# A change to a kernel

A Trainium2 kernel in raw Bass. Each change is traced through the code before it is run; then its result is given, and at the end why.

## The inputs

From the reference program:

~~~python
kernel_name = 'mk_adj_preln_d1_adj_r2_1b1718'
_drawn_inputs = setup_inputs
def setup_inputs(seed: int=0):
    np.random.seed(seed)
    _w = jnp.asarray
    def _rec_inputs():
        import jax
        import jax.numpy as jnp
        _gk = jax.random.key(seed)
        x = -0.0001538 + 1 * jax.random.normal(jax.random.fold_in(_gk, 1), (128, 128, 384), jnp.float32)
        _a = jax.random.bernoulli(jax.random.fold_in(_gk, 2), 0.125, (128, 128, 128))
        _a = jnp.logical_or(_a, jnp.swapaxes(_a, -1, -2))
        _a = jnp.logical_or(_a, jnp.eye(128, dtype=bool))
        adj = _a
        return (x, adj)
    x, adj = _rec_inputs()
    def _L0_gnn_setup():
        import jax, jax.numpy as jnp
        import numpy as np
        B, S, H = (4, 1024, 384)
        NUM_HEADS = 6
        HEAD_SIZE = H // NUM_HEADS
        NEG = -9000000000000000.0
        def _heads(x):
            b, s, _ = x.shape
            return x.reshape(b, s, NUM_HEADS, HEAD_SIZE).transpose(0, 2, 1, 3)
        key = jax.random.key(seed)
        ks = jax.random.split(key, 10)
        seq_inputs = jax.random.normal(ks[0], (B, S, H), dtype=jnp.float32)
        gm = jax.random.randint(ks[1], (B, S, S), 0, 2) > 0
        graph_mask = gm | jnp.eye(S, dtype=bool)[None]
        sc = 1.0 / np.sqrt(H)
        Wq = jax.random.normal(ks[2], (H, H), dtype=jnp.float32) * sc
        bq = jnp.zeros((H,), dtype=jnp.float32)
        Wk = jax.random.normal(ks[3], (H, H), dtype=jnp.float32) * sc
        bk = jnp.zeros((H,), dtype=jnp.float32)
        Wv = jax.random.normal(ks[4], (H, H), dtype=jnp.float32) * sc
        bv = jnp.zeros((H,), dtype=jnp.float32)
        Wf = jax.random.normal(ks[5], (H, H), dtype=jnp.float32) * sc
        bf = jnp.zeros((H,), dtype=jnp.float32)
        return {'seq_inputs': seq_inputs, 'Wq': Wq, 'bq': bq, 'Wk': Wk, 'bk': bk, 'Wv': Wv, 'bv': bv, 'Wf': Wf, 'bf': bf, 'graph_mask': graph_mask}
    _L0_gnn_all = _L0_gnn_setup()
    _L0_gnn_in = {k: v for k, v in _L0_gnn_all.items() if k in ('Wq', 'bq', 'Wk', 'bk', 'Wv', 'bv', 'Wf', 'bf')}
    del _L0_gnn_all
    return {'x': x, 'adj': adj, 'L0_gnn_Wq': _L0_gnn_in['Wq'], 'L0_gnn_bq': _L0_gnn_in['bq'], 'L0_gnn_Wk': _L0_gnn_in['Wk'], 'L0_gnn_bk': _L0_gnn_in['bk'], 'L0_gnn_Wv': _L0_gnn_in['Wv'], 'L0_gnn_bv': _L0_gnn_in['bv'], 'L0_gnn_Wf': _L0_gnn_in['Wf'], 'L0_gnn_bf': _L0_gnn_in['bf']}
def setup_inputs(seed=0):
    import zlib
    import numpy as np
    out = dict(_drawn_inputs(seed))
    spreads = {'L0_gnn_bq': (0.0, 0.8),
     'L0_gnn_bk': (0.0, 0.8),
     'L0_gnn_bv': (0.0, 0.1),
     'L0_gnn_bf': (0.0, 0.1)}
    factors = {}
    for name, (base, spread) in spreads.items():
        noise = np.random.default_rng([zlib.crc32(name.encode()), seed]).standard_normal(out[name].shape)
        drawn = base * np.exp(spread * noise) if base else spread * noise
        out[name] = jnp.asarray(drawn.astype(out[name].dtype))
    for name, factor in factors.items():
        out[name] = (out[name] * factor).astype(out[name].dtype)
    return out
~~~

## The kernel

This version passes the check below. Parts that the changes do not touch are left out, as marked.

~~~python
from contextlib import ExitStack
import concourse.bass as bass
from concourse import mybir
F32 = mybir.dt.float32
F16 = mybir.dt.float16
I32 = mybir.dt.int32
U8 = mybir.dt.uint8
ALU = mybir.AluOpType
ACT = mybir.ActivationFunctionType
AX = mybir.AxisListType
GRAPHS, NODES, FEAT = 128, 128, 384
HEADS, HEAD = 6, 64
PAIRS = HEADS // 2
KT = FEAT // 128
# ... lines 15 to 17 left out
RING = 4
# ... lines 19 to 21 left out
LOAD, STATS, NORM, TURN, AHEAD, LATE = 7, 6, 5, 4, 2, 4
# ... lines 23 to 28 left out
def graph_attention(nc, x, adj, Wq, bq, Wk, bk, Wv, bv, Wf, bf, out):
    ctx = ExitStack()
    with ctx:
        def sb(name, shape, dt=F32):
            return ctx.enter_context(nc.sbuf_tensor(name, shape, dt))
        def ps(name, shape):
            return ctx.enter_context(nc.psum_tensor(name, shape, F32))
        def sem(name):
            return ctx.enter_context(nc.semaphore(name))
# ... lines 38 to 55 left out
        unscale = sb("unscale", [128, 2])
# ... lines 57 to 61 left out
        x_in = sb("x_in", [128, RING, 2, FEAT])
        x_res = sb("x_res", [128, RING, 2, FEAT])
# ... lines 64 to 69 left out
        h = sb("h", [128, 2, KT, 2, NODES])
        h_parts = sb("h_parts", [128, 2, 2, KT * 2 * NODES], F16)
        ht = sb("ht", [128, 2, 2, 2 * KT, 2 * NODES], F16)
        q_hi = sb("q_hi", [128, 2, PAIRS, COLS], F16)
        q_lo = sb("q_lo", [128, 2, PAIRS, COLS], F16)
        k_hi = sb("k_hi", [128, 2, PAIRS, COLS], F16)
# ... lines 76 to 85 stand in the diff
        ct_lo = sb("ct_lo", [128, 2, 2, PAIRS, NODES], F16)
        y = sb("y", [128, 2, FEAT])
        ps_s = ps("ps_s", [128, 2, 2, 512])
        ps_qk = ps("ps_qk", [128, 2, COLS])
# ... lines 90 to 108 left out
        x_loaded = [sem(f"x_loaded{r}") for r in range(RING)]
        xr_loaded = [sem(f"xr_loaded{r}") for r in range(RING)]
# ... lines 111 to 115 left out
        h_ready = sem("h_ready")
        h_hi_ready = sem("h_hi_ready")
        h_lo_ready = sem("h_lo_ready")
# ... lines 119 to 122 left out
        v_ps = sem("v_ps")
# ... lines 124 to 130 left out
        inv_ready = sem("inv_ready")
        probs_ready = sem("probs_ready")
        parts_hi = sem("parts_hi")
        parts_lo = sem("parts_lo")
        pool_parts_lo = sem("pool_parts_lo")
        turned = [[sem(f"turned{b}{i}") for i in range(2)] for b in range(2)]
# ... lines 137 to 141 left out
        y_ready = sem("y_ready")
        stored = [sem(f"stored{i}") for i in range(2)]
        def valid(u):
            return not isinstance(u, int) or 0 <= u < DUOS
# ... lines 146 to 152 stand in the diff
                weights(t)
                slot(t, t % RING)
            with eng.Fori(FIRST, LOOP_END - RING + 1, RING) as base:
                for i in range(RING):
                    slot(base + i, i)
            for t in range(LOOP_END, ENDING):
                slot(t, t % RING)
            ending()
        TILE = [(0, 0), (1, 0), (1, 1), (0, 1), (1, 2), (0, 2)]
        x_rows = x.rearrange("g n f -> n g f")
# ... lines 163 to 166 left out
        def _(sp):
            def load_weight(n, w):
                sp.dma_start(w_raw[n][:, :, :], w.rearrange("(k p) n -> p k n", p=128)).then_inc(w_loaded[n], 16)
            def weights(t):
                if t == 2 - LOAD:
                    load_weight("q", Wq)
# ... lines 173 to 192 stand in the diff
                        if static:
                            wait(sp, h_lo_ready, u + 1)
# ... lines 195 to 227 stand in the diff
                    at = 1 - k // 2
                    wait(sp, mask_ready, t)
                    sp.dma_start(adj_in[:, at, :, :], adj_rows[:, bass.ds(2 * t + GROUP, GROUP), :]
                                 ).then_inc(adj_loaded[at], 16)
# ... lines 232 to 251 stand in the diff
                turn(0, 61)
                store(0, 59)
                turn(1, 61)
                store(1, 59)
                load_residual(63)
                turn(0, 62)
                store(0, 60)
# ... lines 259 to 268 left out
            for i in range(2):
                sp.wait_ge(stored[i], 16 * DUOS)
        @block.tensor
        def _(pe):
            mm = nc.tensor.matmul
            def split_product(psum, parts_a, parts_b, inc):
                todo = [(a, b, i) for i in range(KT) for a, b in ((0, 0), (0, 1), (1, 0))]
                for n, (a, b, i) in enumerate(todo):
                    last = mm(psum, parts_a[a](i), parts_b[b](i), start=n == 0, stop=n == len(todo) - 1)
                last.then_inc(*inc)
            def output_bias():
                pe.wait_ge(bv_ready, 1)
                pe.wait_ge(w_loaded["f"], 16)
                for i in range(KT):
                    last = mm(ps_s[:, 0, 0, 0:FEAT], bv_wide[:, i, :], w_raw["f"][:, i, :], start=i == 0, stop=i == KT - 1)
                last.then_inc(ob_ps, 1)
# ... lines 285 to 307 left out
            def score_products(banks, group, cols):
                for pair in range(PAIRS):
                    for n, (a, b) in enumerate(((q_hi, k_hi), (q_hi, k_lo), (q_lo, k_hi))):
                        for odd in range(2):
                            rows = slice(odd * HEAD, (odd + 1) * HEAD)
                            last = mm(banks[:, odd, pair * NODES:(pair + 1) * NODES], a[rows, group, pair, cols],
                                      b[rows, group, pair, cols], start=n == 0, stop=n == 2)
                last.then_inc(scores_ps, 1)
            def context_products(to, i, ku):
                for pair in range(PAIRS):
                    at = slice(pair * NODES, (pair + 1) * NODES)
                    for n, (a, b) in enumerate(((v_hi, 0), (v_lo, 0), (v_hi, HEADS))):
                        for odd in range(2):
# ... lines 321 to 327 stand in the diff
                def qk_tile(i):
                    if not valid(t + AHEAD):
                        return
                    tile = 3 * (k % 2) + i
                    wn, pair = "qk"[TILE[tile][0]], TILE[tile][1]
                    group, at = 1 - k // 2, slice(pair * 128, (pair + 1) * 128)
# ... lines 334 to 344 left out
                def values(i):
# ... lines 346 to 351 left out
                    else:
                        wait(pe, y_ready, 2 * (t - LATE - 1) + 1 + i)
# ... lines 354 to 365 left out
                def scores_of_group():
# ... lines 367 to 379 left out
                    wait(pe, y_ready, 2 * (t - LATE) + 2)
                    score_products(ps_m, k // 2, slice(3 * NODES, 4 * NODES))
                def contexts(d):
                    u, ku = t - 3 + d, (k - 3 + d) % RING
# ... lines 384 to 387 left out
                    for i in range(2):
                        wait(pe, turned[ku % 2][i], 8 * (u - ku % 2) + 16)
                        last = context_products(ps_s[:, d, i, :], i, ku)
                    last.then_inc(ct_ps, 1)
# ... lines 392 to 413 left out
            def ending():
                def value(i, u):
                    if u == 62:
                        wait(pe, y_ready, 2 * 57 + 1 + i)
# ... lines 418 to 425 left out
                def context(i, u, to):
                    wait(pe, turned[u % 2][i], 8 * (u - u % 2) + 16)
                    last = context_products(to, i, u % RING)
                    if i == 1 or u == 63:
                        last.then_inc(ct_ps, 1)
# ... lines 431 to 440 left out
                wait(pe, y_ready, 2 * 58 + 2)
# ... lines 442 to 458 left out
                for i in range(2):
                    wait(pe, y_ready, 2 * 59 + 1 + i)
# ... lines 461 to 463 left out
                for i in range(2):
                    wait(pe, y_ready, 2 * 60 + 1 + i)
                    projection(i, 62, ps_s[:, 0, i, :])
                    context(i, 63, ps_s[:, 1, i, :])
                for i in range(2):
                    wait(pe, y_ready, 2 * 61 + 1 + i)
# ... lines 470 to 473 left out
        def _(act):
# ... lines 475 to 486 left out
            def slot(t, k):
                static = isinstance(t, int)
                def qk_upper(i):
                    if not valid(t + AHEAD):
                        return
                    which, pair = TILE[3 * (k % 2) + i]
                    wait(act, qk_ps, 3 * (t + AHEAD) + i + 1)
                    if k % 2 == 0 and i == 0:
                        wait(act, scores_ps, 2 * t)
                    if static and t == -AHEAD and i == 0:
                        wait(act, unscale_ready, 2)
                    activation((q_hi, k_hi)[which][:, 1 - k // 2, pair, :], ps_qk[:, (k + i) % 2, :], ACT.Identity,
                               bias=qk_bias[:, which, pair:pair + 1]).then_inc(qk_hi_ready, 1)
                def v_upper(i):
                    if not valid(t):
                        return
# ... lines 503 to 516 stand in the diff
                    u = t - 4 + d
                    if not valid(u):
                        return
                    wait(act, ct_ps, u + 1)
# ... lines 521 to 534 stand in the diff
                    if not valid(u):
                        return
                    if i == 0:
                        wait(act, norm_ready, u + 1)
                        wait(act, h_lo_ready, u - 1)
                    last = activation(h[:, b, :, i, :], x_in[:, r, i, :].rearrange("p (a n) -> p a n", a=KT), ACT.Relu,
                                      bias=shift[:, b, i, 1:2], scale=rstd[:, b, i, 1:2])
                    if i == 1:
                        last.then_inc(h_ready, 1)
                def upper_h():
                    u, b = t + NORM, (k + NORM) % 2
                    if not valid(u):
                        return
                    wait(act, h_ready, u + 1)
                    wait(act, h_turned[b], 8 * (u - b))
                    activation(h_parts[:, b, 0, :], h[:, b, :, :, :].rearrange("p a g n -> p (a g n)"), ACT.Copy
                               ).then_inc(h_hi_ready, 1)
                if static and t == -1:
                    qk_upper(0)
                    qk_upper(1)
                    upper_weight("v")
                    qk_upper(2)
                    norm(0)
                    norm(1)
# ... lines 559 to 585 stand in the diff
                    wait(act, proj_ps, 2 * u - 2)
                    activation(ct_hi[:, u % 2, :, :, :].rearrange("p g a n -> p g (a n)"), to[:, :, 0:FEAT], ACT.Copy
                               ).then_inc(ct_hi_ready, 1)
                def last_upper_context(i):
                    wait(act, ct_ps, 64 + i)
                    wait(act, proj_ps, 2 * 61 + 2)
                    activation(ct_hi[:, 1, i, :, :].rearrange("p a n -> p (a n)"), ps_s[:, 1, i, 0:FEAT], ACT.Copy
                               ).then_inc(ct_hi_ready, 1)
# ... lines 594 to 611 stand in the diff
                exponentials(1, 61)
                upper_probs(0, 61)
                exponentials(0, 62)
                upper_context(59, ps_s[:, 1, :, :])
                v_upper(0, 63)
                v_upper(1, 63)
# ... lines 618 to 632 left out
        def _(dve):
            tt = nc.vector.tensor_tensor
            scalar = nc.vector.tensor_scalar
            def low_weights(names):
                for n in names:
                    i = "qkvf".index(n)
                    dve.wait_ge(w_hi_ready, i + 1)
                    nc.vector.scalar_tensor_tensor(out=w_lo[n][:, :, :], in0=w_raw[n][:, :, :],
                                                   scalar=w_scale[:, i:i + 1], in1=w_hi[n][:, :, :],
                                                   op0=ALU.mult, op1=ALU.subtract).then_inc(w_lo_ready, 1)
# ... lines 643 to 647 left out
            def largest_of_bias():
# ... lines 649 to 653 left out
                tt(largest[:, 0:2], largest[:, 0:2], largest_bias[:, :], ALU.max).then_inc(largest_ready, 1)
            def common_power(c, steps):
                dve.wait_ge(largest_ps, c + 1)
                nc.vector.tensor_reduce(overall[:, c:c + 1], ps_s[0:2, c, 1, 0:128], AX.X, ALU.max).then_inc(scale_step, 1)
# ... lines 658 to 665 left out
            def scales(c, steps):
                at = slice(2 * c, 2 * c + 2)
                dve.wait_ge(power_ps, c + 1)
                nc.vector.reciprocal(inverse[:, at], ps_s[:, c, 1, 128:130]).then_inc(scale_step, 1)
# ... lines 670 to 672 left out
            def scales_qk():
                scales(0, 3)
                dve.wait_ge(scale_ready, 1)
                tt(qk_bias[:, :, :], ps_s[:, 1, 0, 0:2 * KT].rearrange("p (a k) -> p a k", a=2),
                   w_scale[:, 0:2].unsqueeze(2).to_broadcast([128, 2, PAIRS]), ALU.mult).then_inc(unscale_ready, 1)
# ... lines 678 to 680 left out
            def scales_vf():
                scales(1, 8)
                dve.wait_ge(scale_step, 13)
                tt(unscale[:, 1:2], step_of[:, 2:3], step_of[:, 3:4], ALU.mult).then_inc(unscale_ready, 1)
            def output_bias():
                dve.wait_ge(ob_ps, 1)
                dve.wait_ge(bf_loaded, 16)
                tt(out_bias[:, :], ps_s[:, 0, 0, 0:FEAT], bf_rows[:, :], ALU.add).then_inc(ob_ready, 1)
# ... lines 689 to 699 left out
            def slot(t, k):
                static = isinstance(t, int)
                def residual(i):
                    u = t - LATE
                    if not valid(u):
                        return
                    wait(dve, proj_ps, 2 * u + 1 + i)
                    if i == 0:
                        wait(dve, xb_ready, u + 1)
                    wait(dve, stored[i], 16 * u)
                    nc.vector.scalar_tensor_tensor(out=y[:, i, :], in0=ps_m[:, i, 0:FEAT], scalar=unscale[:, 1:2],
                                                   in1=x_res[:, k, i, :], op0=ALU.mult, op1=ALU.add
                                                   ).then_inc(y_ready, 1)
                def qk_lower(i):
                    if not valid(t + AHEAD):
                        return
                    which, pair = TILE[3 * (k % 2) + i]
                    wait(dve, qk_hi_ready, 3 * (t + AHEAD) + i + 1)
                    upper = (q_hi, k_hi)[which][:, 1 - k // 2, pair, :]
                    lower = (q_lo, k_lo)[which][:, 1 - k // 2, pair, :]
# ... lines 720 to 753 stand in the diff
                def spread_done():
                    if valid(t + STATS):
                        wait(dve, bn_done, 2 * (t + STATS) + 2)
                def mean_and_variance():
                    if not valid(t + STATS):
                        return
                    b = (k + STATS) % 2
                    for i in range(2):
                        nc.vector.bn_aggr(moments[:, b, i, :], stats[:, b, i, :]).then_inc(moments_ready, 1)
                def lower_context(d):
                    u = t - 4 + d
                    if not valid(u):
                        return
# ... lines 767 to 785 stand in the diff
                    qk_lower(1)
                    largest_of("f")
                    qk_lower(2)
                    spread()
                    spread_done()
                    mean_and_variance()
                    return
                if static and t == -1:
# ... lines 794 to 796 left out
                    spread()
                    spread_done()
                    mean_and_variance()
                    qk_lower(1)
                    low_weights("v")
                    qk_lower(2)
# ... lines 803 to 866 stand in the diff
                       ct_hi[:, u % 2, :, :, :].rearrange("p g a n -> p g (a n)"), ALU.subtract).then_inc(ct_lo_ready, 1)
                def last_lower_context(i):
                    wait(dve, ct_hi_ready, 64 + i)
                    tt(ct_lo[:, 1, i, :, :].rearrange("p a n -> p (a n)"), ps_s[:, 1, i, 0:FEAT],
                       ct_hi[:, 1, i, :, :].rearrange("p a n -> p (a n)"), ALU.subtract).then_inc(ct_lo_ready, 1)
                def lower_v(i, u):
                    wait(dve, v_hi_ready, 2 * u + 1 + i)
# ... lines 874 to 880 stand in the diff
                    wait(dve, xb_ready, u + 1)
                    if u < IN_PLACE:
                        wait(dve, stored[i], 16 * u)
                    nc.vector.scalar_tensor_tensor(out=x_res[:, u % RING, i, :] if u >= IN_PLACE else y[:, i, :],
                                                   in0=product[:, 0:FEAT], scalar=unscale[:, 1:2],
# ... lines 886 to 891 stand in the diff
                residual(0, 58, ps_qk[:, 0, :])
                residual(1, 58, ps_qk[:, 1, :])
                masked_scores(0, 62, ps_s[:, 0, :, :])
                maxima(0, 62)
                masked_scores(1, 62, ps_s[:, 1, :, :])
                reciprocals(1, 61)
# ... lines 898 to 930 left out
        def _(pool):
# ... lines 932 to 945 left out
            def slot(t, k):
                static = isinstance(t, int)
                def factors():
# ... lines 949 to 951 left out
                    wait(pool, h_ready, u - 1)
# ... lines 953 to 973 left out
                def lower_h(u, b):
# ... lines 975 to 977 left out
                    nc.gpsimd.tensor_tensor(h_parts[:, b, 1, :], h[:, b, :, :, :].rearrange("p a g n -> p (a g n)"),
                                            h_parts[:, b, 0, :], ALU.subtract).then_inc(h_lo_ready, 1)
                def biased_x():
                    u, r = t - 2, (k - 2) % RING
                    if not valid(u):
# ... lines 983 to 999 stand in the diff
                    lower_h(0, 0)
# ... lines 1001 to 1013 stand in the diff
                    wait(pool, adj_loaded[u % RING // 2], 4 * (u - u % RING) + 16)
                    wait(pool, masked, 2 * u)
                    nc.gpsimd.tensor_scalar(mask[:, :, :], adj_in[:, u % RING // 2, :, :], -NEG, NEG, ALU.mult, ALU.add
# ... lines 1017 to 1031 stand in the diff
                mask_of_group(62)
                biased_x(60)
                normalised(0, 61)
                biased_x(61)
                normalised(1, 61)
                lower_probs(0, 61)
# ... lines 1038 to 1062 left out
~~~

## The check

Each version is built for the chip and then run in the instruction-level simulator with its race detector on. The run must end, and the outputs must be finite and agree with the reference within bounds. A version can fail by a data race, a semaphore race, a deadlock, NaN or inf, wrong values, a read of memory that it has not written, or a refusal by the build. The simulator fills memory that was never written with NaN and refuses most reads of bytes that still belong to an earlier tile. The race detector takes semaphore waits and drains, with what follows from them, as order. Queue order serves between TensorE's matmuls and transposes, except in the row-tile case below; on another engine it does not order a compute instruction's write after an earlier compute instruction's read, whatever the distance. It also counts as data races, when nothing orders them, two engines on one PSUM bank and 32-partition quadrant, reads included; two matmuls from different row tiles of one tiling mode into one bank and quadrant; and two Pool instructions in which different Q7 cores both read or both write the same 16 partitions, the cores being counted from each operand's start partition. A wait on an engine's compute instruction covers its earlier compute instructions. Most reads of SBUF or PSUM bytes last written under another tensor's name are refused, padding included.

## Change 1, to the kernel above

~~~diff
--- before.py
+++ after.py
@@ -76,10 +76,10 @@
         k_lo = sb("k_lo", [128, 2, PAIRS, COLS], F16)
         v_hi = sb("v_hi", [128, RING, 2, FEAT], F16)
         v_lo = sb("v_lo", [128, RING, 2, FEAT], F16)
-        s = sb("s", [128, 2, 2, HEADS, NODES])
-        neg_max = sb("neg_max", [128, 2, 2, HEADS])
-        sums = sb("sums", [128, 2, 2, HEADS])
-        inv_sums = sb("inv_sums", [128, 2, 2, HEADS])
+        s = sb("s", [128, 3, 2, HEADS, NODES])
+        neg_max = sb("neg_max", [128, RING, 2, HEADS])
+        sums = sb("sums", [128, RING, 2, HEADS])
+        inv_sums = sb("inv_sums", [128, RING, 2, HEADS])
         parts = sb("parts", [128, 2, 2, 2, HEADS * NODES], F16)
         pt = sb("pt", [128, 3, 2, 2 * HEADS, NODES], F16)
         ct_hi = sb("ct_hi", [128, 2, 2, PAIRS, NODES], F16)
@@ -146,7 +146,7 @@
         def wait(eng, semaphore, value):
             if not isinstance(value, int) or value > 0:
                 eng.wait_ge(semaphore, value)
-        def turned_buffer(k):
+        def buffer(k):
             return 0 if k % 2 == 0 else 1 + k // 2
         def slots(eng, slot, ending, weights=lambda t: None):
             for t in range(-LOAD, FIRST):
@@ -173,20 +173,18 @@
                     load_weight("k", Wk)
             def slot(t, k):
                 static = isinstance(t, int)
-                def load_x():
-                    if not valid(t + LOAD):
-                        return
+                def load_x(i, semaphore, value):
                     u, r = t + LOAD, (k + LOAD) % RING
-                    if static and t < RING:
-                        wait(sp, h_ready, u - RING + 1)
-                    else:
-                        wait(sp, h_lo_ready, t + TURN + 1)
-                    sp.dma_start(x_in[:, r, :, :], x_rows[:, bass.ds(2 * u, 2), :]).then_inc(x_loaded[r], 16)
-                def load_residual():
+                    if valid(u):
+                        wait(sp, semaphore, value)
+                        sp.dma_start(x_in[:, r, i, :], x_rows[:, bass.ds(2 * u + i, 1), :].rearrange("n g f -> n (g f)")
+                                     ).then_inc(x_loaded[r], 16)
+                def load_residual(i, semaphore, value):
                     u, r = t - 1, (k - 1) % RING
                     if valid(u):
-                        wait(sp, v_ps, 2 * t + 2)
-                        sp.dma_start(x_res[:, r, :, :], x_rows[:, bass.ds(2 * u, 2), :]).then_inc(xr_loaded[r], 16)
+                        wait(sp, semaphore, value)
+                        sp.dma_start(x_res[:, r, i, :], x_rows[:, bass.ds(2 * u + i, 1), :].rearrange("n g f -> n (g f)")
+                                     ).then_inc(xr_loaded[r], 16)
                 def turn_h():
                     u, b = t + TURN, (k + TURN) % 2
                     if valid(u):
@@ -195,33 +193,54 @@
                             wait(sp, v_ps, 2 * t + 2)
                         sp.dma_start_transpose(ht[:, k // 2, k % 2, :, :].rearrange("p a (g n) -> p (a g) n", g=2),
                                                h_parts[:, b, :, :].rearrange("p a n -> p (a n)")).then_inc(h_turned[b], 16)
-                def store(i):
+                def store(i, semaphore, value):
                     u = t - LATE
                     if valid(u):
-                        if k % 2 == 1:
-                            wait(sp, parts_lo, 2 * (t - 1) + 1 + i)
-                        else:
-                            wait(sp, y_ready, 2 * u + 1 + i)
+                        wait(sp, semaphore, value)
                         sp.dma_start(out_rows[:, bass.ds(2 * u + i, 1), :].rearrange("n g f -> n (g f)"), y[:, i, :]
                                      ).then_inc(stored[i], 16)
                 def turn(i):
-                    u, b = t - 1, (k - 1) % 2
+                    u, b, ku = t - 2, k % 2, (k - 2) % RING
                     if valid(u):
                         if static:
                             wait(sp, parts_lo, 2 * u + 1 + i)
-                        sp.dma_start_transpose(pt[:, turned_buffer((k - 1) % RING), i, :, :],
-                                               parts[:, b, i, :, :].rearrange("p a n -> p (a n)")).then_inc(turned[b][i], 16)
-                if not static or t != 1 - TURN:
-                    load_x()
-                load_residual()
-                turn_h()
-                for i in range(2):
-                    store(i)
-                    turn(i)
+                        sp.dma_start_transpose(pt[:, buffer(ku), i, :, :], parts[:, b, i, :, :].rearrange("p a n -> p (a n)")
+                                               ).then_inc(turned[b][i], 16)
+                if static and t < RING:
+                    if t != 1 - TURN:
+                        for i in range(2):
+                            load_x(i, h_ready, t + LOAD - RING + 1)
+                    for i in range(2):
+                        load_residual(i, v_ps, 2 * t + 2)
+                    turn_h()
+                    for i in range(2):
+                        store(i, y_ready, 2 * (t - LATE) + 1 + i)
+                        turn(i)
+                elif k % 2 == 0:
+                    load_x(0, parts_lo, 2 * (t - 2) + 1)
+                    turn(0)
+                    load_x(1, h_lo_ready, t + TURN + 1)
+                    load_residual(0, v_ps, 2 * t + 2)
+                    turn_h()
+                    load_residual(1, parts_lo, 2 * (t - 2) + 2)
+                    turn(1)
+                    for i in range(2):
+                        store(i, y_ready, 2 * (t - LATE) + 1 + i)
+                else:
+                    load_x(0, h_lo_ready, t + TURN + 1)
+                    load_residual(0, v_ps, 2 * t + 2)
+                    turn_h()
+                    store(0, y_ready, 2 * (t - LATE) + 1)
+                    turn(0)
+                    store(1, parts_lo, 2 * (t - 2) + 2)
+                    turn(1)
+                    load_x(1, h_lo_ready, t + TURN + 1)
+                    load_residual(1, v_ps, 2 * t + 2)
                 if static and t == 1 - TURN:
                     load_weight("v", Wv)
                     load_weight("f", Wf)
-                    load_x()
+                    for i in range(2):
+                        load_x(i, h_ready, t + LOAD - RING + 1)
                     sp.dma_start(bf_rows[:, :], bf.rearrange("(a n) -> a n", a=1).to_broadcast([128, FEAT])
                                  ).then_inc(bf_loaded, 16)
                 if k % 2 == 0 and valid(t + 2) and (not static or t >= -2):
@@ -232,20 +251,23 @@
             def ending():
                 def load_residual(u):
                     wait(sp, y_ready, 2 * (u - RING) + 2)
-                    sp.dma_start(x_res[:, u % RING, :, :], x_rows[:, 2 * u:2 * u + 2, :]).then_inc(xr_loaded[u % RING], 16)
+                    for i in range(2):
+                        sp.dma_start(x_res[:, u % RING, i, :], x_rows[:, 2 * u + i, :]).then_inc(xr_loaded[u % RING], 16)
                 def turn(i, u):
                     if u == 61:
                         wait(sp, pool_parts_lo, 1 + i)
                     else:
-                        wait(sp, parts_lo, 2 * u - 1 + i)
+                        wait(sp, parts_lo, 2 * u + 1 + i if u == 60 else 2 * u - 1 + i)
                     wait(sp, ct_ps, u - 1 if u % 2 == 0 else u - RING + 1)
-                    sp.dma_start_transpose(pt[:, turned_buffer(u % RING), i, :, :],
+                    sp.dma_start_transpose(pt[:, buffer(u % RING), i, :, :],
                                            parts[:, u % 2, i, :, :].rearrange("p a n -> p (a n)")).then_inc(turned[u % 2][i], 16)
                 def store(i, u):
                     wait(sp, y_ready, 2 * u + 1 + i)
                     sp.dma_start(out_rows[:, 2 * u + i, :], x_res[:, u % RING, i, :] if u >= IN_PLACE else y[:, i, :]
                                  ).then_inc(stored[i], 16)
                 load_residual(61)
+                turn(0, 60)
+                turn(1, 60)
                 store(0, 58)
                 store(1, 58)
                 load_residual(62)
@@ -321,7 +343,7 @@
                             rows = slice(odd * HEAD, (odd + 1) * HEAD)
                             f = (2 * pair + odd) * HEAD
                             last = mm(to[rows, at], a[:, ku, i, f:f + HEAD],
-                                      pt[:, turned_buffer(ku), i, b + odd * PAIRS + pair, :], start=n == 0, stop=n == 2)
+                                      pt[:, buffer(ku), i, b + odd * PAIRS + pair, :], start=n == 0, stop=n == 2)
                 return last
             def slot(t, k):
                 static = isinstance(t, int)
@@ -503,14 +525,14 @@
                     wait(act, v_ps, 2 * t + 1 + i)
                     wait(act, ct_ps, t - RING + 1)
                     activation(v_hi[:, k, i, :], ps_m[:, i, 0:FEAT], ACT.Copy).then_inc(v_hi_ready, 1)
-                def exponentials(i, odd, u=t - 1, b=(k - 1) % 2):
+                def exponentials(i, u, ku, odd):
                     if not valid(u):
                         return
                     if odd == 0:
                         wait(act, max_ready, 2 * u + 1 + i)
                     for hd in range(odd * PAIRS, (odd + 1) * PAIRS):
-                        last = activation(s[:, b, i, hd, :], s[:, b, i, hd, :], ACT.Exp,
-                                          bias=neg_max[:, b, i, hd:hd + 1], accum_out=sums[:, b, i, hd:hd + 1])
+                        last = activation(s[:, buffer(ku), i, hd, :], s[:, buffer(ku), i, hd, :], ACT.Exp,
+                                          bias=neg_max[:, ku, i, hd:hd + 1], accum_out=sums[:, ku, i, hd:hd + 1])
                     if odd == 1:
                         last.then_inc(exp_done, 1)
                 def upper_context(d):
@@ -521,14 +543,13 @@
                     wait(act, proj_ps, 2 * u - 2)
                     activation(ct_hi[:, 1 - d, :, :, :].rearrange("p g a n -> p g (a n)"), ps_s[:, d, :, 0:FEAT],
                                ACT.Copy).then_inc(ct_hi_ready, 1)
-                def upper_probs(i):
-                    u = t - 1
+                def upper_probs(i, u, ku):
                     if not valid(u):
                         return
                     wait(act, probs_ready, 2 * u + 1 + i)
-                    b = (k - 1) % 2
+                    b = ku % 2
                     wait(act, turned[b][i], 8 * (u - b))
-                    activation(parts[:, (k - 1) % 2, i, 0, :], s[:, (k - 1) % 2, i, :, :].rearrange("p h n -> p (h n)"),
+                    activation(parts[:, b, i, 0, :], s[:, buffer(ku), i, :, :].rearrange("p h n -> p (h n)"),
                                ACT.Copy).then_inc(parts_hi, 1)
                 def norm(i):
                     u, r, b = t + NORM, (k + NORM) % RING, (k + NORM) % 2
@@ -559,27 +580,39 @@
                     upper_h()
                     upper_weight("f")
                     return
+                last, older = (k - 1) % RING, (k - 2) % RING
                 if k % 2 == 1:
+                    exponentials(1, t - 2, older, 0)
+                    exponentials(1, t - 2, older, 1)
                     upper_context(0)
                     upper_context(1)
-                exponentials(0, 0)
-                qk_upper(0)
-                exponentials(0, 1)
-                v_upper(0)
-                v_upper(1)
-                exponentials(1, 0)
-                qk_upper(1)
-                exponentials(1, 1)
-                upper_probs(0)
-                if k % 2 == 1:
+                    upper_probs(0, t - 2, older)
+                    exponentials(0, t - 1, last, 0)
+                    qk_upper(0)
+                    exponentials(0, t - 1, last, 1)
+                    v_upper(0)
+                    v_upper(1)
+                    exponentials(1, t - 1, last, 0)
+                    qk_upper(1)
+                    exponentials(1, t - 1, last, 1)
+                    upper_probs(1, t - 2, older)
+                    upper_probs(0, t - 1, last)
                     norm(0)
                     qk_upper(2)
+                    norm(1)
+                    upper_h()
                 else:
+                    qk_upper(0)
+                    upper_probs(1, t - 2, older)
+                    v_upper(0)
+                    v_upper(1)
+                    exponentials(0, t - 1, last, 0)
+                    qk_upper(1)
+                    exponentials(0, t - 1, last, 1)
+                    norm(0)
                     qk_upper(2)
-                    norm(0)
-                upper_probs(1)
-                norm(1)
-                upper_h()
+                    norm(1)
+                    upper_h()
             def ending():
                 def upper_context(u, to):
                     wait(act, ct_ps, u + 1)
@@ -594,18 +627,19 @@
                 def exponentials(i, u):
                     wait(act, max_ready, 2 * u + 1 + i)
                     for hd in range(HEADS):
-                        last = activation(s[:, u % 2, i, hd, :], s[:, u % 2, i, hd, :], ACT.Exp,
-                                          bias=neg_max[:, u % 2, i, hd:hd + 1], accum_out=sums[:, u % 2, i, hd:hd + 1])
+                        last = activation(s[:, buffer(u % RING), i, hd, :], s[:, buffer(u % RING), i, hd, :], ACT.Exp,
+                                          bias=neg_max[:, u % RING, i, hd:hd + 1], accum_out=sums[:, u % RING, i, hd:hd + 1])
                     last.then_inc(exp_done, 1)
                 def upper_probs(i, u):
                     wait(act, probs_ready, 2 * u + 1 + i)
                     wait(act, turned[u % 2][i], 8 * (u - u % 2))
-                    activation(parts[:, u % 2, i, 0, :], s[:, u % 2, i, :, :].rearrange("p h n -> p (h n)"), ACT.Copy
+                    activation(parts[:, u % 2, i, 0, :], s[:, buffer(u % RING), i, :, :].rearrange("p h n -> p (h n)"), ACT.Copy
                                ).then_inc(parts_hi, 1)
                 def v_upper(i, u):
                     wait(act, v_ps, 2 * u + 1 + i)
                     wait(act, ct_ps, u - RING + 1)
                     activation(v_hi[:, u % RING, i, :], ps_m[:, i, 0:FEAT], ACT.Copy).then_inc(v_hi_ready, 1)
+                upper_probs(1, 60)
                 exponentials(0, 61)
                 v_upper(0, 62)
                 v_upper(1, 62)
@@ -720,34 +754,35 @@
                     nc.vector.scalar_tensor_tensor(out=lower, in0=ps_qk[:, (k + i) % 2, :],
                                                    scalar=qk_bias[:, which, pair:pair + 1], in1=upper,
                                                    op0=ALU.add, op1=ALU.subtract).then_inc(qk_out, 1)
-                def reciprocals(i, u=t - 1, b=(k - 1) % 2):
+                def reciprocals(i, u, ku):
                     if not valid(u):
                         return
                     wait(dve, exp_done, 2 * u + 1 + i)
-                    nc.vector.reciprocal(inv_sums[:, b, i, :], sums[:, b, i, :]).then_inc(inv_ready, 1)
-                def masked_scores(i, u, b):
+                    nc.vector.reciprocal(inv_sums[:, ku, i, :], sums[:, ku, i, :]).then_inc(inv_ready, 1)
+                def masked_scores(i, u, ku):
                     if not valid(u):
                         return
                     wait(dve, scores_ps, 2 * u + 1 + i)
                     wait(dve, mask_ready, u + 1)
-                    wait(dve, parts_lo, 2 * u - 3 + i)
+                    b = ku % 2
+                    wait(dve, parts_lo, (2 * u - 3 if b == 0 else 2 * u - 7) + i)
                     banks = ps_s[:, i, :, :] if b == 0 else (ps_qk, ps_m)[i]
                     nc.vector.scalar_tensor_tensor(
-                        out=s[:, b, i, :, :], in0=banks[:, :, 0:PAIRS * NODES], scalar=unscale[:, 0:1],
+                        out=s[:, buffer(ku), i, :, :], in0=banks[:, :, 0:PAIRS * NODES], scalar=unscale[:, 0:1],
                         in1=mask[:, 2 * b + i:2 * b + i + 1, :].to_broadcast([128, HEADS, NODES]),
                         op0=ALU.mult, op1=ALU.add).then_inc(masked, 1)
-                def maxima(i, u, b):
+                def maxima(i, u, ku):
                     if not valid(u):
                         return
                     wait(dve, masked, 2 * u + 1 + i)
-                    nc.vector.tensor_reduce(neg_max[:, b, i, :], s[:, b, i, :, :], AX.X, ALU.max,
+                    nc.vector.tensor_reduce(neg_max[:, ku, i, :], s[:, buffer(ku), i, :, :], AX.X, ALU.max,
                                             negate=True).then_inc(max_ready, 1)
                 def spread():
                     u = t + STATS
                     if not valid(u):
                         return
                     r = (k + STATS) % RING
-                    wait(dve, x_loaded[r], 4 * (u - r) + 16)
+                    wait(dve, x_loaded[r], 8 * (u - r) + 32)
                     wait(dve, norm_ready, u - 1)
                     for i in range(2):
                         nc.vector.bn_stats(stats[:, r % 2, i, :], x_in[:, r, i, :]).then_inc(bn_done, 1)
@@ -767,19 +802,18 @@
                     wait(dve, ct_hi_ready, u + 1)
                     tt(ct_lo[:, 1 - d, :, :, :].rearrange("p g a n -> p g (a n)"), ps_s[:, d, :, 0:FEAT],
                        ct_hi[:, 1 - d, :, :, :].rearrange("p g a n -> p g (a n)"), ALU.subtract).then_inc(ct_lo_ready, 1)
-                def lower_probs(i):
-                    u = t - 1
+                def lower_probs(i, u, ku):
                     if not valid(u):
                         return
                     wait(dve, parts_hi, 2 * u + 1 + i)
-                    tt(parts[:, (k - 1) % 2, i, 1, :], s[:, (k - 1) % 2, i, :, :].rearrange("p h n -> p (h n)"),
-                       parts[:, (k - 1) % 2, i, 0, :],
-                       ALU.subtract).then_inc(parts_lo, 1)
+                    tt(parts[:, ku % 2, i, 1, :], s[:, buffer(ku), i, :, :].rearrange("p h n -> p (h n)"),
+                       parts[:, ku % 2, i, 0, :], ALU.subtract).then_inc(parts_lo, 1)
                 def lower_v(i):
                     if not valid(t):
                         return
                     wait(dve, v_hi_ready, 2 * t + 1 + i)
                     tt(v_lo[:, k, i, :], ps_m[:, i, 0:FEAT], v_hi[:, k, i, :], ALU.subtract).then_inc(v_ready, 1)
+                last, older = (k - 1) % RING, (k - 2) % RING
                 if static and t == -2:
                     qk_lower(0)
                     largest_of("v")
@@ -803,64 +837,61 @@
                     output_bias()
                     return
                 if k % 2 == 1:
-                    for i in range(2):
-                        masked_scores(i, t - 1, 0)
-                    for i in range(2):
-                        masked_scores(i, t, 1)
-                    maxima(0, t - 1, 0)
+                    masked_scores(0, t - 1, last)
+                    masked_scores(1, t - 1, last)
+                    masked_scores(0, t, k)
+                    reciprocals(1, t - 2, older)
+                    masked_scores(1, t, k)
+                    maxima(0, t - 1, last)
                     lower_context(0)
                     lower_context(1)
-                    maxima(1, t - 1, 0)
+                    maxima(1, t - 1, last)
+                    reciprocals(0, t - 1, last)
                     qk_lower(0)
-                    reciprocals(0)
                     lower_v(0)
                     lower_v(1)
+                    lower_probs(0, t - 2, older)
+                    residual(0)
+                    reciprocals(1, t - 1, last)
+                    qk_lower(1)
                     spread()
                     spread_done()
-                    residual(0)
+                    residual(1)
                     mean_and_variance()
-                    qk_lower(1)
-                    residual(1)
-                    reciprocals(1)
-                    lower_probs(0)
-                    maxima(0, t, 1)
+                    lower_probs(1, t - 2, older)
+                    lower_probs(0, t - 1, last)
                     qk_lower(2)
-                    lower_probs(1)
+                    maxima(0, t, k)
                 else:
-                    maxima(1, t - 1, 1)
                     qk_lower(0)
-                    reciprocals(0)
                     lower_v(0)
+                    lower_probs(1, t - 2, older)
                     lower_v(1)
                     spread()
+                    reciprocals(0, t - 1, last)
                     spread_done()
                     qk_lower(1)
                     mean_and_variance()
-                    reciprocals(1)
-                    lower_probs(0)
+                    maxima(1, t - 1, last)
                     qk_lower(2)
                     residual(0)
-                    lower_probs(1)
                     residual(1)
             def ending():
                 def masked_scores(i, u, banks):
                     wait(dve, scores_ps, 2 * u + 1 + i)
                     wait(dve, mask_ready, u + 1)
-                    if u == 63:
-                        wait(dve, pool_parts_lo, 1 + i)
-                    else:
-                        wait(dve, parts_lo, 2 * u - 3 + i)
+                    wait(dve, parts_lo, (2 * u - 3 if u == 62 else 2 * u - 7) + i)
                     nc.vector.scalar_tensor_tensor(
-                        out=s[:, u % 2, i, :, :], in0=banks[:, :, 0:PAIRS * NODES], scalar=unscale[:, 0:1],
+                        out=s[:, buffer(u % RING), i, :, :], in0=banks[:, :, 0:PAIRS * NODES], scalar=unscale[:, 0:1],
                         in1=mask[:, u % 2 * 2 + i:u % 2 * 2 + i + 1, :].to_broadcast([128, HEADS, NODES]),
                         op0=ALU.mult, op1=ALU.add).then_inc(masked, 1)
                 def maxima(i, u):
                     wait(dve, masked, 2 * u + 1 + i)
-                    nc.vector.tensor_reduce(neg_max[:, u % 2, i, :], s[:, u % 2, i, :, :], AX.X, ALU.max,
+                    nc.vector.tensor_reduce(neg_max[:, u % RING, i, :], s[:, buffer(u % RING), i, :, :], AX.X, ALU.max,
                                             negate=True).then_inc(max_ready, 1)
                 def reciprocals(i, u):
                     wait(dve, exp_done, 2 * u + 1 + i)
-                    nc.vector.reciprocal(inv_sums[:, u % 2, i, :], sums[:, u % 2, i, :]).then_inc(inv_ready, 1)
+                    nc.vector.reciprocal(inv_sums[:, u % RING, i, :], sums[:, u % RING, i, :]).then_inc(inv_ready, 1)
                 def lower_context(u, to):
                     wait(dve, ct_hi_ready, u + 1)
                     tt(ct_lo[:, u % 2, :, :, :].rearrange("p g a n -> p g (a n)"), to[:, :, 0:FEAT],
@@ -874,7 +905,7 @@
                     tt(v_lo[:, u % RING, i, :], ps_m[:, i, 0:FEAT], v_hi[:, u % RING, i, :], ALU.subtract).then_inc(v_ready, 1)
                 def lower_probs(i, u):
                     wait(dve, parts_hi, 2 * u + 1 + i)
-                    tt(parts[:, u % 2, i, 1, :], s[:, u % 2, i, :, :].rearrange("p h n -> p (h n)"), parts[:, u % 2, i, 0, :],
+                    tt(parts[:, u % 2, i, 1, :], s[:, buffer(u % RING), i, :, :].rearrange("p h n -> p (h n)"), parts[:, u % 2, i, 0, :],
                        ALU.subtract).then_inc(parts_lo, 1)
                 def residual(i, u, product):
                     wait(dve, proj_ps, 2 * u + 1 + i)
@@ -886,6 +917,7 @@
                                                    in1=x_res[:, u % RING, i, :], op0=ALU.mult, op1=ALU.add
                                                    ).then_inc(y_ready, 1)
                 maxima(1, 61)
+                lower_probs(1, 60)
                 lower_v(0, 62)
                 reciprocals(0, 61)
                 lower_v(1, 62)
@@ -983,17 +1015,16 @@
                         return
                     if static and u == 0:
                         pool.wait_ge(ob_ready, 1)
-                    wait(pool, xr_loaded[r], 4 * (u - r) + 16)
+                    wait(pool, xr_loaded[r], 8 * (u - r) + 32)
                     nc.gpsimd.tensor_tensor(x_res[:, r, :, :], x_res[:, r, :, :],
                                             out_bias[:, :].unsqueeze(1).to_broadcast([128, 2, FEAT]), ALU.add
                                             ).then_inc(xb_ready, 1)
-                def normalised(i):
-                    u, b = t - 1, (k - 1) % 2
+                def normalised(i, u, ku):
                     if not valid(u):
                         return
                     wait(pool, inv_ready, 2 * u + 1 + i)
-                    nc.gpsimd.tensor_tensor(s[:, b, i, :, :], s[:, b, i, :, :],
-                                            inv_sums[:, b, i, :].unsqueeze(2).to_broadcast([128, HEADS, NODES]),
+                    nc.gpsimd.tensor_tensor(s[:, buffer(ku), i, :, :], s[:, buffer(ku), i, :, :],
+                                            inv_sums[:, ku, i, :].unsqueeze(2).to_broadcast([128, HEADS, NODES]),
                                             ALU.mult).then_inc(probs_ready, 1)
                 if static and t == -1 - TURN:
                     factors()
@@ -1001,13 +1032,17 @@
                     return
                 if static and t < -1:
                     lower_h(t + TURN + 1, (k + TURN + 1) % 2)
-                biased_x()
                 if not static or t >= 0:
                     lower_h(t + TURN, (k + TURN) % 2)
-                normalised(0)
-                if k % 2 == 0:
+                biased_x()
+                last, older = (k - 1) % RING, (k - 2) % RING
+                if k % 2 == 1:
+                    normalised(1, t - 2, older)
+                    normalised(0, t - 1, last)
+                    normalised(1, t - 1, last)
+                else:
                     mask_of_group()
-                normalised(1)
+                    normalised(0, t - 1, last)
                 factors()
             def ending():
                 def mask_of_group(u):
@@ -1017,15 +1052,15 @@
                                             ).then_inc(mask_ready, 2)
                 def normalised(i, u):
                     wait(pool, inv_ready, 2 * u + 1 + i)
-                    nc.gpsimd.tensor_tensor(s[:, u % 2, i, :, :], s[:, u % 2, i, :, :],
-                                            inv_sums[:, u % 2, i, :].unsqueeze(2).to_broadcast([128, HEADS, NODES]),
+                    nc.gpsimd.tensor_tensor(s[:, buffer(u % RING), i, :, :], s[:, buffer(u % RING), i, :, :],
+                                            inv_sums[:, u % RING, i, :].unsqueeze(2).to_broadcast([128, HEADS, NODES]),
                                             ALU.mult).then_inc(probs_ready, 1)
                 def lower_probs(i, u):
                     wait(pool, parts_hi, 2 * u + 1 + i)
-                    nc.gpsimd.tensor_tensor(parts[:, u % 2, i, 1, :], s[:, u % 2, i, :, :].rearrange("p h n -> p (h n)"),
+                    nc.gpsimd.tensor_tensor(parts[:, u % 2, i, 1, :], s[:, buffer(u % RING), i, :, :].rearrange("p h n -> p (h n)"),
                                             parts[:, u % 2, i, 0, :], ALU.subtract).then_inc(pool_parts_lo, 1)
                 def biased_x(u):
-                    wait(pool, xr_loaded[u % RING], 4 * (u - u % RING) + 16)
+                    wait(pool, xr_loaded[u % RING], 8 * (u - u % RING) + 32)
                     nc.gpsimd.tensor_tensor(x_res[:, u % RING, :, :], x_res[:, u % RING, :, :],
                                             out_bias[:, :].unsqueeze(1).to_broadcast([128, 2, FEAT]), ALU.add
                                             ).then_inc(xb_ready, 1)
~~~

### Trace

1. Hunks in order.
- `s` becomes 3 deep; `neg_max`, `sums` and `inv_sums` become RING deep. `turned_buffer` is renamed `buffer` (0 for even duos, 1 or 2 for odd).
- SP `load_x` and `load_residual` are split into halves with chosen waits; `turn` handles duo t-2 instead of t-1; the SP order now depends on parity.
- SP ending: residual halves, new `turn(0,60)` and `turn(1,60)`, parts_lo value.
- PE: renamed index only.
- Act: exponentials, `upper_probs` and the slot order change; the ending adds `upper_probs(1, 60)`.
- DVE: `s` reuse waits, x_loaded value, slot order, ending `lower_probs(1, 60)`; the pool_parts_lo wait for duo 63 goes.
- Pool: xr_loaded value, slot order, indices.

2. Counts on the counting semaphores. Each must be met in (duo, i) order.
- masked: odd slots give (0,t-1),(1,t-1),(0,t),(1,t). In order.
- max_ready: odd (0,t-1),(1,t-1),(0,t); even (1,t-1). At t=5: (0,4),(1,4),(0,5); t=6: (1,5). In order.
- exp_done, inv_ready and probs_ready: odd (1,t-2),(0,t-1),(1,t-1); even (0,t-1). At t=6: (0,5); t=7: (1,5),(0,6),(1,6). In order.
- parts_hi and parts_lo: odd (0,t-2),(1,t-2),(0,t-1); even (1,t-2). t=7: (0,5),(1,5),(0,6); t=8: (1,6). `2 * u + 1 + i` fits all of them.

3. x_loaded: two DMAs of 16 per duo and ring slot. Duo 5, r=1: 8*4+32=64, which is two rounds of 32. Two DMAs share a semaphore, but the wait asks for the full sum of both and the next round is held back (step 4), so no partial count passes. xr_loaded is the same.

4. Does `load_x(0, parts_lo, 2 * (t - 2) + 1)` free x_in of duo t+3? Its readers are the bn_stats of DVE slot t-3 and Act `norm` of slot t-2. The count comes from `lower_probs(0, t-2)` in DVE slot t-1, which waited parts_hi from Act slot t-1, after that norm. Covered, along with the old x_loaded wait. The other halves wait h_lo_ready t+5, which follows h_ready t+5. The static form waits h_ready t+4: at t=-3 duo 4 replaces duo 0 and needs 1. Correct.

5. x_res of duo t-5 is replaced in slot t. Its last reader is `residual` in DVE slot t-1. The even half 1 waits parts_lo 2(t-2)+2, a DVE instruction of slot t, later than that residual. The other halves wait v_ps 2t+2. One printed PE branch waits y_ready 2(t-5)+1+i before values; the other branch's condition is left out. The scores of the odd duo's graph 1 lie in ps_m, so an odd value product can follow only a masked_scores read of slot t, again after residual. The changed order keeps residual in slot t-1 ahead of both.

6. In the dynamic loop, is `turn` without its own wait ordered?
- Even t: parts_lo 2(t-2)+1 directly precedes turn(0), and 2(t-2)+2 precedes turn(1).
- Odd t: turn(0) follows `store(0, y_ready, 2 * (t - LATE) + 1)`. DVE runs `lower_probs(0, t - 2, older)` before `residual(0)`, so that count covers it. turn(1) follows parts_lo 2(t-2)+2.
- `store(1, parts_lo, ...)` needs y[:,1]: DVE runs residual(1) before lower_probs(1, t-2). A wait on an engine's compute instruction covers its earlier compute instructions. Covered.
- turn_h: both parities meet h_lo_ready t+5 and v_ps 2t+2 first.

7. pt reuse. The bank index d matches upper_context only if contexts runs in even slots, for duos t-3 and t-2. Even turn at t overwrites buffer 0, last read for duo t-4 in PE slot t-2. DVE slot t-1 has lower_context(1), which waited ct_hi_ready t-3 behind ct_ps, before lower_probs(0, t-2). The SP wait covers it. Odd duos reuse a buffer after four duos; longer margin.

8. `s` reuse. Even duo u overwrites u-2, last read by lower_probs, count 2(u-2)+1+i = 2u-3+i. Odd overwrites u-4, count 2u-7+i. Both match, and the producing instructions stand in earlier DVE slots, so DVE does not block itself: duo 6 is masked in slot 7, lower_probs(1,4) ran in slot 6.

9. Small tensors, four deep. neg_max[u] is rewritten after reciprocals(u-4) saw exp_done. sums[u] is rewritten by Act after max_ready of u, later on DVE than reciprocals(u-4). inv_sums[u] is rewritten after lower_probs(u-4), which saw parts_hi, behind probs_ready. All ordered by waits.

10. parts reuse. Act waits turned[b][i] at 8*(u-b). Duo 6: 48, that is duos 0, 2, 4. The last was turned in SP slot 6, and Act asks in slot 7. DVE writes the lower half after parts_hi.

11. Does any slot form a cycle? Odd t: DVE masks t-1, then (0,t); `reciprocals(1, t-2)` waits Act's first exponentials, which needs maxima(1,t-2) of DVE slot t-1. Act upper_context needs contexts of PE slot t-1, which need turns of SP slot t-1, whose parts_lo comes from DVE slot t-1, and PSUM freed by masked(·,t-1), first on DVE here. `upper_probs(0,t-2)` needs Pool slot t-1. reciprocals(1,t-1) needs exponentials after qk_upper(1), which does not need the later residual(1).
Even t: Act upper_probs(1,t-2) needs normalised(1,t-2) of Pool slot t-1, and DVE puts lower_probs(1,t-2) after lower_v(0), which Act serves afterwards in the same order. spread at t+1 needs load_x of SP slot t; SP's waits there ask counts of slot t or earlier. biased_x (duo t-2) needs SP slot t-1 only. No cycle found; some PE waits are left out.

12. Ending. After slot 61 the parts_lo count is 121; the new lower_probs(1,60) gives 122. `turn(0,60)` and `turn(1,60)` ask 121 and 122 and ct_ps 59, reached by PE slot 60 (duo 58). Act runs upper_probs(1,60) first, Pool having normalised it in slot 61. Duo 61 goes through pool_parts_lo; duo 62 asks 2*62-1=123, correct. Masking 62 asks 121+i (duo 60). Masking 63 asks 119+i, duo 59, which last held buffer(3)=2, while Pool reads duo 61 in buffer 1; the removed pool wait is not needed. turned[1] before parts of 63: 8*62=496, 31 duos of 16. Correct.

13. Legality and space. Halves have shape [128, 384] on both sides, the same form as the stores. `s` grows 6144 B per partition. The printed large tensors sum to 144384 B; with weights raw, upper and lower (about 36864 B) near 181 KB, under about 208 KiB, though small ones are left out. All transposing DMAs still issue from SP, one stream.

14. Weighing: no fault found. The riskiest access is the odd-slot `turn(0)` behind y_ready, closed by lower_probs(0, t-2) standing before residual(0) on DVE; next is x_in half 0 behind parts_lo, closed in step 4. Remaining risk is in left-out PE waits. The forecast is a pass.

Verdict before the run: it passes the check (chance of passing: 84 in 100).

### Result

The version passed the check. It also gave the right result on a Trainium2 chip.

## Why change 1 passed

A near version deadlocked:

~~~text
DeadlockException: Deadlock detected!
simulate(): machine quiescent with 51 timeline(s) still parked — deadlock:
  core 0 I-3262: parked on SemWait { wait: SyncWait { sync_type: semaphore, id: 157, ant_name: Some("turned01"), wait_mode: sem_ge_imm, wait_value: Some(480), wait_reg: None }, receive_overhead_ns: 29 }
  core 0 I-3279: parked on Devic
~~~

From that version to this one:

~~~diff
--- before.py
+++ after.py
@@ -211,6 +211,6 @@
                         for i in range(2):
                             load_x(i, h_ready, t + LOAD - RING + 1)
-                    load_residual(0, h_lo_ready, t + TURN + 1)
-                    load_residual(1, v_ps, 2 * t + 2)
+                    for i in range(2):
+                        load_residual(i, v_ps, 2 * t + 2)
                     turn_h()
                     for i in range(2):
@@ -220,16 +220,15 @@
                     load_x(0, parts_lo, 2 * (t - 2) + 1)
                     turn(0)
-                    load_residual(0, h_lo_ready, t + TURN + 1)
-                    load_residual(1, v_ps, 2 * t + 2)
+                    load_x(1, h_lo_ready, t + TURN + 1)
+                    load_residual(0, v_ps, 2 * t + 2)
                     turn_h()
-                    load_x(1, parts_lo, 2 * (t - 2) + 2)
+                    load_residual(1, parts_lo, 2 * (t - 2) + 2)
                     turn(1)
                     for i in range(2):
                         store(i, y_ready, 2 * (t - LATE) + 1 + i)
                 else:
-                    load_residual(0, h_lo_ready, t + TURN + 1)
-                    load_residual(1, v_ps, 2 * t + 2)
+                    load_x(0, h_lo_ready, t + TURN + 1)
+                    load_residual(0, v_ps, 2 * t + 2)
                     turn_h()
-                    load_x(0, h_lo_ready, t + TURN + 1)
                     store(0, y_ready, 2 * (t - LATE) + 1)
                     turn(0)
@@ -237,4 +236,5 @@
                     turn(1)
                     load_x(1, h_lo_ready, t + TURN + 1)
+                    load_residual(1, v_ps, 2 * t + 2)
                 if static and t == 1 - TURN:
                     load_weight("v", Wv)
@@ -856,6 +856,6 @@
                     qk_lower(1)
                     spread()
+                    spread_done()
                     residual(1)
-                    spread_done()
                     mean_and_variance()
                     lower_probs(1, t - 2, older)
@@ -869,8 +869,8 @@
                     lower_v(1)
                     spread()
+                    reciprocals(0, t - 1, last)
                     spread_done()
+                    qk_lower(1)
                     mean_and_variance()
-                    reciprocals(0, t - 1, last)
-                    qk_lower(1)
                     maxima(1, t - 1, last)
                     qk_lower(2)
~~~

The easiest place to break was the set of SP waits in the last slots. `h_lo_ready` gains 1 per duo from `lower_h`. With 128 graphs in duos 0 to 63 it stops at 64. A wait for `t + TURN + 1` is therefore reachable only up to t=59.

In the new code `load_x` uses that value in the slots from RING on, and it waits inside `if valid(u):` with u = t + 7, so its last use is t=56, asking 61. `turn_h` asks the same value, `u + 1` with u = t + 4, in static slots; its last valid slot is t=59, asking 64, which is just reached. `load_residual`, valid for u = t - 1, uses `v_ps` 2t+2 or `parts_lo` 2(t-2)+2. At t=60 these ask 122 and 118, both reachable.

The near version put `load_residual(0, h_lo_ready, t + TURN + 1)` between `turn(0)` and `turn(1)` of the even slot. At t=60 it is valid for duo 59 and asks 65, which never comes. `turn(1)` of duo 58 stands behind it, so `turned[0][1]` stays at 29 × 16 = 464. The message shows a wait on turned01 for 480, exactly one turn short. That waiter is PE for the context of duo 58 (8 × 58 + 16); the message does not name it. The rule, a wait above a semaphore's final total never ends, comes from the code's counts. The message shows the deadlock.

The trace in hindsight. The forecast was right. Steps 6, 8 and 12 carry most of it: the turns' cover, the reuse of `s` and the ending counts recount correctly. Step 11 says Act serves `lower_probs(1, t-2)` and `lower_v(0)` "in the same order". That is false: Act runs `upper_probs(1, t - 2, older)` before `v_upper(0)`, while DVE runs `lower_v(0)` first. No cycle follows, since `upper_probs` waits on `probs_ready` and `turned` counts of earlier slots, and `v_upper` waits on `v_ps` and `ct_ps`.

The search in step 11 was for cycles only. Step 4 named `h_lo_ready` t+5 without testing its ceiling of 64 at the last trips, the risk that the near version met. Step 5 rested on left-out PE conditions, and step 11 on left-out PE waits. The pass settles those doubts for the simulated run, and the chip gave the right result.

To carry over. When a DMA in a software pipeline is given another semaphore to wait on, compare the value asked in its last valid slot with that semaphore's final total, because work at one pipeline offset may outlive the producer at another.
